# A change to a kernel

A Trainium2 kernel in raw Bass. Each change is traced through the code before it is run; then its result is given, and at the end why.

## The inputs

From the reference program:

~~~python
kernel_name = 'mk_seq_postln_d2_jaxref_r4_d9ccb4'
~~~

The reference program's inputs, by name, type and shape:

~~~text
L0_attn_x: float32 [4, 512, 512]
L0_attn_W_qkv: float32 [512, 3072]
L0_attn_W_out: float32 [2048, 512]
L0_attn_s: float32 [1, 8, 4]
L0_ffn_lut: float32 [16]
L0_ffn_gate_idx: int32 [1376, 512]
L0_ffn_up_idx: int32 [1376, 512]
L0_ffn_down_idx: int32 [512, 1376]
L1_attn_W_Q: float32 [32, 512, 64]
L1_attn_W_K: float32 [8, 512, 64]
L1_attn_W_V: float32 [8, 512, 64]
L1_attn_W_O: float32 [8, 64, 512]
L1_ffn_w_gate_up: float32 [4096, 512]
L1_ffn_w_proj: float32 [512, 2048]
~~~

## The kernel

This version passes the check below. Parts that the changes do not touch are left out, as marked.

~~~python
from contextlib import ExitStack
import concourse.bass as bass
from concourse import mybir
ALU = mybir.AluOpType
ACT = mybir.ActivationFunctionType
AX = mybir.AxisListType
F32 = mybir.dt.float32
F32R = mybir.dt.float32r
BF16 = mybir.dt.bfloat16
U16 = mybir.dt.uint16
I32 = mybir.dt.int32
P = 128
B, L, D = 4, 512, 512
KT = D // P
QT = L // P
HD = 64
SCALE = HD ** -0.5
NKV = 8
GQ = 4
NPAIR = GQ // 2
GW = (GQ + 2) * HD
# ... lines 22 to 26 left out
LUT = 16
LUT_COLS = 2 * KT * INTER + IT * D
LUT_CHUNKS = 64
LC = LUT_COLS // LUT_CHUNKS
# ... lines 31 to 45 left out
def stand(s, engine):
    engine.sem_inc(s.stood, 1)
# ... lines 48 to 54 left out
def mm3(nc, out, w, x, first=True, last=True, on_last=None):
    ins = None
    n = len(w)
    for i in range(n):
# ... lines 59 to 61 left out
        ins = nc.tensor.matmul(out, wl, xh, start=False, stop=last and i == n - 1)
    return ins
def load_and_transpose(s, xT_hi, xT_lo):
    nc = s.nc
    with ExitStack() as ctx:
        sem = lambda name: s.semaphore(ctx, name)
# ... lines 68 to 80 left out
        def _(pe):
            pe.wait_ge(ident_in, 16)
            for b in range(B):
                pe.wait_ge(x_in[b], 16)
                for kt in range(KT):
                    n = b * KT + kt
                    if n >= 2:
                        pe.wait_ge(lo_done, n - 1)
                    for t in range(QT):
                        last = nc.tensor.transpose(s.T[:, n % 2, P * t:P * (t + 1)],
                                                   s.x[:, QT * b + t, P * kt:P * (kt + 1)], s.ident[:])
                    last.then_inc(t_ready, 1)
        @block.scalar
        def _(act):
            for n in range(B * KT):
                act.wait_ge(t_ready, n + 1)
                nc.scalar.copy(xT_hi[:, n % KT, L * (n // KT):L * (n // KT + 1)],
                               s.T[:, n % 2, :]).then_inc(hi_done, 1)
        @block.vector
        def _(dve):
            for n in range(B * KT):
                cols = slice(L * (n // KT), L * (n // KT + 1))
                dve.wait_ge(hi_done, n + 1)
                nc.vector.tensor_tensor(xT_lo[:, n % KT, cols], s.T[:, n % 2, :],
                                        xT_hi[:, n % KT, cols].bitcast(F32), ALU.subtract).then_inc(lo_done, 1)
NH = B * GQ
TILES = NH * QT
UNIT = GQ * QT
T_LAG, AV_LAG, O_LAG = 7, 9, 13
SLOTS = TILES + O_LAG - 1
# ... lines 111 to 115 left out
def turn(slot):
    b, at = divmod(slot, UNIT)
# ... lines 118 to 121 left out
TURNS = {n: turn(n) for n in range(TILES) if turn(n)}
# ... lines 123 to 128 left out
def rope_at(slot, lag):
    c = TURNS.get(slot - lag)
    return c if c and c[0] in ROPE_COLS else None
def first_attention(s, xT_hi, xT_lo):
    nc = s.nc
    with ExitStack() as ctx:
        sb = lambda name, shape, dt=F32: ctx.enter_context(nc.sbuf_tensor(name, shape, dt))
        sem = lambda name: s.semaphore(ctx, name)
        raw = sb("b_raw", [P, KT * GW])
        wq = [sb(f"b_wq_{n}", [P, KT, GW], F32R) for n in ("hi", "lo")]
        wo = [sb(f"b_wo_{n}", [P, NPAIR, D], F32R) for n in ("hi", "lo")]
        q = [sb(f"b_q_{n}", [P, NPAIR, L], F32R) for n in ("hi", "lo")]
        k = [sb(f"b_k_{n}", [P, 2, L], F32R) for n in ("hi", "lo")]
        v = sb("b_v", [P, 2, QT, P], F32R)
        rope_x = sb("b_rope_x", [P, L])
        rope_s = sb("b_rope_s", [P, L])
        cos = sb("b_cos", [P, L])
        sin = sb("b_sin", [P, L])
# ... lines 147 to 153 stand in the diff
        sink_g = sb("b_sink_g", [P, GQ])
        nsink_g = sb("b_nsink_g", [P, GQ])
        mx = sb("b_mx", [P, 2, QT])
        nm = sb("b_nm", [P, 2, QT])
        rs = sb("b_rs", [P, 2, QT])
        es = sb("b_es", [P, 2, QT])
        den = sb("b_den", [P, QT])
# ... lines 161 to 168 stand in the diff
        raw_hi = sem("b_raw_hi")
        raw_lo = sem("b_raw_lo")
        m_ready = sem("b_m_ready")
        m_free = sem("b_m_free")
# ... lines 173 to 191 left out
        t_hi = sem("b_t_hi")
        t_lo = sem("b_t_lo")
        av_done = sem("b_av_done")
        o_low = sem("b_o_low")
        o_add = sem("b_o_add")
        o_hi = sem("b_o_hi")
# ... lines 198 to 211 stand in the diff
            sp.dma_start(cos[:], s.cos_d).then_inc(const_in, 16)
            sp.dma_start(sin[:], s.sin_d).then_inc(const_in, 16)
            sp.dma_start(sink[:], s.sink_d).then_inc(const_in, 16)
            sp.dma_start(lut[:], s.lut_d).then_inc(const_in, 16)
            sp.dma_start(rope_x[:, 0:2 * P], s.window_d).then_inc(const_in, 16)
            sp.dma_start(FULL_RAW, s.wqkv_d[0]).then_inc(raw_in, 16)
            with sp.Fori(0, NKV) as g:
                for n in range(CPG):
                    if n == 1:
                        sp.wait_ge(raw_lo, 2 * g + 1)
                        sp.dma_start(raw[:, 0:NPAIR * D].rearrange("p (k n) -> p k n", k=NPAIR),
                                     s.wout_d[g]).then_inc(raw_in, 16)
                    if n == 4:
# ... lines 225 to 237 stand in the diff
        @block.tensor
        def _(pe):
            pe.wait_ge(window_cast, 2)
            with pe.Fori(0, NKV) as g:
                def misc(c):
# ... lines 243 to 250 left out
                    elif c[0] == "vt":
                        pe.wait_ge(rope_in, NR * g + ROPE[("kv", b)] + 1)
                        stand(s, pe)
                        for t in range(QT):
                            last = nc.tensor.transpose(s.M[:, HD * t:HD * (t + 1)],
                                                       rope_x[HD:P, P * t:P * (t + 1)], s.ident[HD:P, HD:P])
                        last.then_inc(m_ready, 1)
# ... lines 258 to 263 left out
                def scores(m):
                    b, h, t = m // UNIT, m // QT % GQ, m % QT
# ... lines 266 to 269 left out
                    pe.wait_ge(s_free, TILES * g + max(SB, m + 1))
# ... lines 271 to 273 left out
                    lo = max(0, t - 1) * P
                    nc.tensor.matmul(s.S[:, m % SB, lo:(t + 1) * P], ident_bf[:],
                                     window[:, 2 * P - ((t + 1) * P - lo):2 * P], start=False, stop=False)
                    nc.tensor.matmul(s.S[:, m % SB, :], qh, kl, start=False, stop=False)
                    nc.tensor.matmul(s.S[:, m % SB, :], ql, kh, start=False, stop=True).then_inc(s_ready, 1)
                def transposes(m):
                    head, kt = divmod(m, QT)
                    if kt == 0:
                        pe.wait_ge(p_norm, QT * (NH * g + head + 1))
                    pe.wait_ge(t_lo, TILES * g + m + 1)
                    for t in range(QT):
                        last = nc.tensor.transpose(s.T[:, kt % 2, P * t:P * (t + 1)],
                                                   probs[:, head % 3, t, P * kt:P * (kt + 1)], s.ident[:])
                    last.then_inc(t_ready, 1)
                def values(m):
                    head, kt = divmod(m, QT)
                    if kt == 0:
                        pe.wait_ge(v_done, B * g + head // GQ + 1)
# ... lines 292 to 298 stand in the diff
                for c in FIRST_TURNS:
                    misc(c)
                for n in range(SLOTS):
                    if n < TILES:
# ... lines 303 to 305 left out
                    if 0 <= n - AV_LAG < TILES:
                        values(n - AV_LAG)
                    if 0 <= n - T_LAG < TILES:
                        transposes(n - T_LAG)
                for c in LAST_TURNS:
# ... lines 311 to 318 stand in the diff
                def times_sin(c):
                    r = rows_of(c)
                    pool.wait_ge(rope_sh, NR * g + ROPE[c] + 1)
                    nc.gpsimd.tensor_tensor(rope_s[r, :], rope_s[r, :], sin[r, :], ALU.mult).then_inc(rope_sin, 1)
                def times_cos(c):
                    r = rows_of(c)
                    pool.wait_ge(rope_sh, NR * g + ROPE[c] + 1)
                    nc.gpsimd.tensor_tensor(rope_x[r, :], rope_x[r, :], cos[r, :], ALU.mult).then_inc(rope_cos, 1)
                def rotate(c):
# ... lines 328 to 330 left out
                    nc.gpsimd.tensor_tensor(rope_x[r, :], rope_x[r, :], rope_s[r, :], ALU.add).then_inc(rope_r, 1)
                def rope_rest(c):
# ... lines 333 to 335 left out
                    pool.wait_ge(rope_hi, NR * g + ROPE[c] + 1)
                    nc.gpsimd.tensor_tensor(q[1][:, i, :], rope_x[:], q[0][:, i, :].bitcast(F32),
                                            ALU.subtract).then_inc(rope_lo, 1)
                def o_rest(p):
# ... lines 340 to 354 stand in the diff
                    rotate(c)
# ... lines 356 to 363 stand in the diff
                    head, at = divmod(n - O_LAG - 2, QT)
                    if 0 <= head < NH and at == 0 and head % 2:
                        o_rest(head // 2)
        @block.scalar
        def _(act):
            act.sem_inc(s_free, SB)
            act.wait_ge(const_in, 16 * 5)
            nc.scalar.copy(window[:], rope_x[:, 0:2 * P]).then_inc(window_cast, 1)
            nc.scalar.copy(ident_bf[:], s.ident[:]).then_inc(window_cast, 1)
            with act.Fori(0, NKV) as g:
                def rope_evacuate(c):
# ... lines 375 to 379 left out
                    nc.scalar.copy(rope_x[:], s.M[:]).then_inc(rope_in, 1)
                    act.wait_ge(rope_in, e + 1)
                    act.sem_inc(m_free, 1)
                def rope_split(c):
                    act.wait_ge(rope_r, NR * g + ROPE[c] + 1)
                    if c[0] == "kv":
                        nc.scalar.copy(k[0][HD:P, c[1] % 2, :], rope_x[0:HD, :])
                        nc.scalar.copy(k[0][0:HD, c[1] % 2, :], rope_x[0:HD, :]).then_inc(rope_hi, 1)
                    else:
                        nc.scalar.copy(q[0][:, int(c[0][1]), :], rope_x[:]).then_inc(rope_hi, 1)
                def exponentials(m):
                    head, t = divmod(m, QT)
                    act.wait_ge(nm_ready, TILES * g + m + 1)
                    nc.scalar.activation(probs[:, head % 3, t, :], s.S[:, m % SB, :], ACT.Exp, bias=nm[:, head % 2, t:t + 1],
                                         scale=SCALE, accum_out=rs[:, head % 2, t:t + 1]).then_inc(s_free, 1)
                    if t == QT - 1:
                        nc.scalar.activation(es[:, head % 2, :], nm[:, head % 2, :], ACT.Exp,
                                             bias=sink_g[:, head % GQ:head % GQ + 1]).then_inc(es_done, 1)
# ... lines 398 to 404 left out
                nc.scalar.copy(wq[0][:].rearrange("p k n -> p (k n)"), raw[:]).then_inc(raw_hi, 1)
                for c in FIRST_TURNS[0:2]:
                    rope_evacuate(c)
                    rope_split(c)
                for n in range(SLOTS + 2):
# ... lines 410 to 416 stand in the diff
                        act.wait_ge(o_lo, NPAIR * B * g + head // 2)
                        nc.scalar.copy(o32[HD * (head % 2):HD * (head % 2 + 1), :], o_bank[head % 2][HD:P, :]).then_inc(o_low, 1)
                    if 0 <= head < NH and at == 1 and head % 2:
                        act.wait_ge(o_add, NH * g + head + 3)
                        b = head // GQ
                        act.wait_ge(m_ready, NCH * g + (CHUNK[("out", b - 1, QT - 1)] + 1 if b else 0))
                        nc.scalar.copy(o[0][:, head // 2 % NPAIR, :], o32[:]).then_inc(o_hi, 1)
                    if 0 <= n - 1 < TILES:
# ... lines 425 to 427 left out
                    head, at = divmod(n - 5, QT)
                    if 0 <= head < NH and at < 2:
                        normalise(head, range(2 * at, 2 * at + 2))
                    if n == UNIT + 2:
                        act.wait_ge(raw_in, 32 * g + 32)
                        nc.scalar.copy(wo[0][:].rearrange("p k n -> p (k n)"),
                                       raw[:, 0:NPAIR * D]).then_inc(raw_hi, 1)
                    if rope_at(n, 0):
                        rope_evacuate(rope_at(n, 0))
        @block.vector
# ... lines 438 to 462 stand in the diff
                    nc.vector.reduce_max(mx[:, head % 2, t:t + 1], s.S[:, m % SB, :], AX.X).then_inc(mx_done, 1)
                    dve.wait_ge(mx_done, TILES * g + m + 1)
                    nc.vector.tensor_scalar(nm[:, head % 2, t:t + 1], mx[:, head % 2, t:t + 1], -SCALE,
                                            nsink_g[:, head % GQ:head % GQ + 1], ALU.mult, ALU.min).then_inc(nm_ready, 1)
                def denominators(head):
                    par = head % 2
                    dve.wait_ge(es_done, NH * g + head + 1)
                    nc.vector.tensor_tensor(den[:], rs[:, par, :], es[:, par, :], ALU.add).then_inc(den_done, 1)
                    dve.wait_ge(den_done, NH * g + head + 1)
                    nc.vector.reciprocal(rden[:, par, :], den[:]).then_inc(rden_done, 1)
                def rope_swap(c):
# ... lines 474 to 476 left out
                    stand(s, dve)
                    nc.vector.stream_shuffle(rope_s[r, :], rope_x[r, :], SWAP16).then_inc(rope_sh, 1)
                def keys_rest(c):
                    par = c[1] % 2
                    dve.wait_ge(rope_hi, NR * g + ROPE[c] + 1)
                    for half in range(2):
                        ins = nc.vector.tensor_tensor(k[1][HD * half:HD * (half + 1), par, :], rope_x[0:HD, :],
                                                      k[0][0:HD, par, :].bitcast(F32), ALU.subtract)
                    ins.then_inc(rope_lo, 1)
                def v_split(c):
# ... lines 487 to 492 left out
                    nc.vector.tensor_tensor(v[:, par, :, HD:P], mv, v[:, par, :, 0:HD].bitcast(F32),
                                            ALU.subtract).then_inc(v_done, 1)
                    dve.wait_ge(v_done, n + 1)
                    dve.sem_inc(m_free, 1)
                def add_output(c):
                    dve.wait_ge(m_ready, NCH * g + CHUNK[c] + 1)
                    xt = s.x[:, QT * c[1] + c[2], :]
                    nc.vector.tensor_tensor(xt, xt, s.M[:], ALU.add).then_inc(m_free, 1)
                nc.vector.tensor_copy(sink_g[:], sink[:, bass.ds(GQ * g, GQ)]).then_inc(sink_done, 1)
                nc.vector.tensor_scalar(nsink_g[:], sink[:, bass.ds(GQ * g, GQ)], -1.0, None,
                                        ALU.mult).then_inc(sink_done, 1)
                dve.wait_ge(raw_hi, 2 * g + 1)
                nc.vector.tensor_tensor(wq[1][:].rearrange("p k n -> p (k n)"), raw[:],
                                        wq[0][:].rearrange("p k n -> p (k n)").bitcast(F32),
                                        ALU.subtract).then_inc(raw_lo, 1)
                rope_swap(("q0", 0))
# ... lines 509 to 514 stand in the diff
                    if 0 <= head < NH and at == 0:
                        denominators(head)
# ... lines 517 to 526 stand in the diff
                        dve.wait_ge(o_low, NH * g + head + 1)
                        nc.vector.tensor_tensor(o32[rows, :], o_bank[head % 2][0:HD, :], o32[rows, :], ALU.add).then_inc(o_add, 1)
                    if n < TILES:
                        maximum(n)
                    if rope_at(n, 1):
                        rope_swap(rope_at(n, 1))
                    if n == UNIT + 2:
                        dve.wait_ge(raw_hi, 2 * g + 2)
                        nc.vector.tensor_tensor(wo[1][:].rearrange("p k n -> p (k n)"), raw[:, 0:NPAIR * D],
                                                wo[0][:].rearrange("p k n -> p (k n)").bitcast(F32),
                                                ALU.subtract).then_inc(raw_lo, 1)
                    c = rope_at(n, 5)
                    if c and c[0] == "kv":
                        keys_rest(c)
                    c = TURNS.get(n)
                    if c and c[0] == "vt":
# ... lines 543 to 550 stand in the diff
    def __init__(self, nc, ctx, name):
        sb = lambda n, shape, dt=F32: ctx.enter_context(nc.sbuf_tensor(f"{name}n_{n}", shape, dt))
        sem = lambda n: ctx.enter_context(nc.semaphore(f"{name}n_{n}"))
        self.stats = sb("stats", [P, QT, 6])
# ... lines 555 to 565 left out
        self.t_hi = sem("t_hi")
        self.t_lo = sem("t_lo")
def norm_vector(s, n, x_of, xn, b, dve):
# ... lines 569 to 571 left out
    for t in range(QT):
        dve.wait_ge(n.stats_done, QT * b + t + 1)
        stand(s, dve)
        nc.vector.bn_aggr(n.mv[:, t, :], n.stats[:, t, :]).then_inc(n.mv_done, 1)
    dve.wait_ge(n.mv_done, QT * b + QT)
    nc.vector.tensor_scalar(n.var[:], n.mv[:, :, 1], EPS, None, ALU.add).then_inc(n.var_done, 1)
# ... lines 578 to 580 left out
    for t in range(QT):
        nc.vector.tensor_scalar(xn[:, t, :], x_of(t), n.mv[:, t, 0:1], n.rstd[:, t:t + 1],
                                ALU.subtract, ALU.mult).then_inc(n.xn_done, 1)
# ... lines 584 to 586 left out
def transpose_tensor(s, n, xn, b, pe):
    nc = s.nc
    pe.wait_ge(n.xn_done, QT * b + QT)
    for kt in range(KT):
        if kt >= 2:
            pe.wait_ge(n.t_lo, KT * b + kt - 1)
        for t in range(QT):
            last = nc.tensor.transpose(s.T[:, kt % 2, P * t:P * (t + 1)], xn[:, t, P * kt:P * (kt + 1)], s.ident[:])
        last.then_inc(n.t_ready, 1)
def transpose_scalar(s, n, xT, b, act):
    for kt in range(KT):
        act.wait_ge(n.t_ready, KT * b + kt + 1)
        s.nc.scalar.copy(xT[0][:, kt, :], s.T[:, kt % 2, :]).then_inc(n.t_hi, 1)
def transpose_vector(s, n, xT, b, dve):
    for kt in range(KT):
        dve.wait_ge(n.t_hi, KT * b + kt + 1)
        s.nc.vector.tensor_tensor(xT[1][:, kt, :], s.T[:, kt % 2, :], xT[0][:, kt, :].bitcast(F32),
                                  ALU.subtract).then_inc(n.t_lo, 1)
def load_split(s, src, whi, wlo, rounds, cols, name):
    nc = s.nc
    with ExitStack() as ctx:
# ... lines 608 to 620 left out
        def _(act):
            for r in range(rounds):
                act.wait_ge(raw_in[r % 2], 16 * (r // 2 + 1))
                nc.scalar.copy(whi(r), raw[:, r % 2, :]).then_inc(hi_done, 1)
        @block.vector
        def _(dve):
            for r in range(rounds):
                dve.wait_ge(hi_done, r + 1)
                nc.vector.tensor_tensor(wlo(r), raw[:, r % 2, :], whi(r).bitcast(F32),
                                        ALU.subtract).then_inc(lo_done, 1)
# ... lines 631 to 633 left out
def first_ffn(s, whi, wlo):
    nc = s.nc
    gate, up, down = 0, KT * INTER, 2 * KT * INTER
    with ExitStack() as ctx:
        sb = lambda name, shape, dt=F32: ctx.enter_context(nc.sbuf_tensor(name, shape, dt))
        sem = lambda name: ctx.enter_context(nc.semaphore(name))
        n = Norm(nc, ctx, "d")
        xn = sb("d_xn", [P, QT, D])
        xT = [sb(f"d_xT_{m}", [P, KT, L], F32R) for m in ("hi", "lo")]
        silu = sb("d_silu", [P, L])
        h32 = sb("d_h32", [P, L])
        h = [sb(f"d_h_{m}", [P, 2, L], F32R) for m in ("hi", "lo")]
# ... lines 646 to 672 left out
        def _(sp):
            sp.dma_start(q_raw[:, 0, 0:P], s.blocks_d).then_inc(blocks_in, 16)
            sp.wait_ge(blocks_cast, 1)
            with sp.Fori(0, B) as b:
                for q in range(PPB):
                    sp.wait_ge(q_cast, PPB * b + q + 1)
                    sp.dma_start(q_raw[:, q % 2, :], s.wt_d[PPB * b + q]).then_inc(q_in[q % 2], 16)
                    if q >= 1:
                        sp.wait_ge(q_done, PPB * b + q + 2)
                        stand(s, sp)
                        sp.dma_start(s.wq_d[PPB * b + q - 1], q_t[:, (q - 1) % 2, :]).then_inc(q_out[(q - 1) % 2], 16)
                sp.wait_ge(q_done, PPB * b + PPB + 2)
                stand(s, sp)
# ... lines 686 to 689 left out
        def _(pe):
            pe.wait_ge(blocks_cast, 1)
            with pe.Fori(0, B) as b:
                transpose_tensor(s, n, xn, b, pe)
                def project(out, base, it):
                    w = width(it)
                    cols = [base + kt * INTER + P * it for kt in range(KT)]
                    return mm3(nc, out, [(whi[:, c:c + w], wlo[:, c:c + w]) for c in cols],
                               [(xT[0][:, kt, :], xT[1][:, kt, :]) for kt in range(KT)])
                def finish(it):
                    k, c = width(it), down + it * D
                    pe.wait_ge(h_lo, IT * b + it + 1)
                    for t in range(QT):
                        tok = slice(P * t, P * (t + 1))
                        last = mm3(nc, s.S[:, t, :], [(h[0][0:k, it % 2, tok], h[1][0:k, it % 2, tok])],
                                   [(whi[0:k, c:c + D], wlo[0:k, c:c + D])], it == 0, it == IT - 1)
                    last.then_inc(down_done, 1)
# ... lines 707 to 713 left out
                for it in range(IT):
                    w = width(it)
                    sums(pieces_of(it - 1)[0:1])
                    project(s.T[0:w, it % 2, :], gate, it).then_inc(gate_ready, 1)
# ... lines 718 to 727 left out
        def _(act):
            act.sem_inc(q_cast, 2)
            act.wait_ge(blocks_in, 16)
            nc.scalar.copy(blocks[:], q_raw[:, 0, 0:P]).then_inc(blocks_cast, 1)
            with act.Fori(0, B) as b:
                norm_scalar(s, n, b, act)
                transpose_scalar(s, n, xT, b, act)
                for it in range(IT):
                    w = width(it)
                    act.wait_ge(gate_ready, IT * b + it + 1)
                    nc.scalar.activation(silu[0:w, :], s.T[0:w, it % 2, :], ACT.Silu).then_inc(silu_done, 1)
                    act.wait_ge(h_done, IT * b + it + 1)
                    nc.scalar.copy(h[0][0:w, it % 2, :], h32[0:w, :]).then_inc(h_hi, 1)
                    for q in pieces_of(it):
                        act.wait_ge(q_in[q % 2], 16 * (PPB // 2 * b + q // 2 + 1))
                        act.wait_ge(q_done, PPB * b + q + 1)
                        nc.scalar.copy(q_w[:, q % 2, :], q_raw[:, q % 2, :])
                        nc.scalar.activation(q_abs[:, q % 2, :], q_raw[:, q % 2, :], ACT.Abs).then_inc(q_cast, 1)
        @block.vector
        def _(dve):
            dve.sem_inc(q_scaled, 1)
            dve.sem_inc(q_done, 2)
            with dve.Fori(0, B) as b:
# ... lines 751 to 753 left out
                def quantise(q):
# ... lines 755 to 758 left out
                    nc.vector.tensor_scalar(q_scale[:], s.M[:, 0:QP], 1.0 / GROUP, QUANT_MIN,
                                            ALU.mult, ALU.max).then_inc(q_scaled, 1)
                    dve.wait_ge(q_scaled, m + 2)
                    dve.wait_ge(q_out[par], 16 * (PPB // 2 * b + q // 2))
                    nc.vector.scalar_tensor_tensor(t, q_scale[:], 0.5 + 2.0 ** -9, a,
                                                   ALU.mult, ALU.is_lt).then_inc(q_step, 1)
                    dve.wait_ge(q_step, 4 * m + 1)
                    nc.vector.tensor_tensor(t, t, q_scale[:], ALU.mult).then_inc(q_step, 1)
                    dve.wait_ge(q_step, 4 * m + 2)
                    nc.vector.tensor_tensor(t, t, a, ALU.subtract).then_inc(q_step, 1)
                    dve.wait_ge(q_step, 4 * m + 3)
                    nc.vector.tensor_tensor(t, t, a, ALU.add).then_inc(q_step, 1)
                    dve.wait_ge(q_step, 4 * m + 4)
                    nc.vector.scalar_tensor_tensor(t.bitcast(U16), q_w[:, par, :].bitcast(U16), 0x8000, t.bitcast(U16),
                                                   ALU.bitwise_and, ALU.bitwise_or).then_inc(q_done, 1)
                for it in range(IT):
# ... lines 775 to 779 left out
                    nc.vector.tensor_tensor(h32[0:w, :], silu[0:w, :], s.O[0:w, :], ALU.mult).then_inc(h_done, 1)
                    dve.wait_ge(h_hi, IT * b + it + 1)
                    nc.vector.tensor_tensor(h[1][0:w, it % 2, :], h32[0:w, :], h[0][0:w, it % 2, :].bitcast(F32),
                                            ALU.subtract).then_inc(h_lo, 1)
# ... lines 784 to 786 left out
                for t in range(QT):
                    nc.vector.tensor_tensor(x_of(t), xn[:, t, :], s.S[:, t, :], ALU.add).then_inc(x_added, 1)
def load_second(s, w):
    nc = s.nc
    with ExitStack() as ctx:
# ... lines 792 to 798 left out
        slot = [0, 4, 5, 6]
        @block.sync
        def _(sp):
            blocks = [s.w_q_d[g] for g in range(GQ)] + [s.w_k_d, s.w_v_d, s.w_o_d]
# ... lines 803 to 805 left out
        def _(act):
            for i in range(4):
                if i == 0:
                    act.wait_ge(summed, GQ - 1)
                else:
                    act.wait_ge(raw_in[slot[i]], 16)
                nc.scalar.copy(w[0][:, i].rearrange("p k n -> p (k n)"), raw[:, slot[i], :]).then_inc(hi_done, 1)
        @block.vector
        def _(dve):
            dve.wait_ge(raw_in[0], 16)
            for g in range(1, GQ):
# ... lines 817 to 819 left out
                nc.vector.tensor_tensor(raw[:, 0, :], raw[:, 0, :], raw[:, g, :], ALU.add).then_inc(summed, 1)
            for i in range(4):
                dve.wait_ge(hi_done, i + 1)
                nc.vector.tensor_tensor(w[1][:, i].rearrange("p k n -> p (k n)"), raw[:, slot[i], :],
                                        w[0][:, i].rearrange("p k n -> p (k n)").bitcast(F32),
                                        ALU.subtract).then_inc(lo_done, 1)
# ... lines 826 to 831 left out
def e_misc(slot):
    j, at = divmod(slot, 2 * QT)
    what = {0: "pq", 2: "pk", 4: "pv", 7: "vt"}.get(at)
    return (what, j + 1) if what and j + 1 < E_PAIRS else None
def second_attention(s, w):
    nc = s.nc
    with ExitStack() as ctx:
        sb = lambda name, shape, dt=F32: ctx.enter_context(nc.sbuf_tensor(name, shape, dt))
        sem = lambda name: ctx.enter_context(nc.semaphore(name))
        n = Norm(nc, ctx, "e")
        xn = sb("e_xn", [P, QT, D])
        xT = [sb(f"e_xT_{m}", [P, KT, L], F32R) for m in ("hi", "lo")]
        q = [sb(f"e_q_{m}", [P, 2, L], F32R) for m in ("hi", "lo")]
        k = [sb(f"e_k_{m}", [P, 2, L], F32R) for m in ("hi", "lo")]
# ... lines 846 to 848 left out
        pT = [sb(f"e_pT_{m}", [P, QT, L], F32R) for m in ("hi", "lo")]
        o32 = sb("e_o32", [P, L])
        o = [sb(f"e_o_{m}", [P, E_PAIRS, L], F32R) for m in ("hi", "lo")]
        causal = sb("e_causal", [P, P], I32)
# ... lines 853 to 876 left out
        t_hi = sem("e_t_hi")
# ... lines 878 to 888 left out
        def _(pe):
            pe.wait_ge(consts, 5)
            with pe.Fori(0, B) as b:
                def misc(c):
# ... lines 893 to 898 left out
                    elif c[0] == "vt":
                        pe.wait_ge(vT_done, E_PAIRS * b + c[1] + 1)
                        for t in range(QT):
                            last = nc.tensor.transpose(s.M[:, P * t:P * (t + 1)], vT[:, P * t:P * (t + 1)], s.ident[:])
                        last.then_inc(m_ready, 1)
                    else:
                        i = ("pq", "pk", "pv").index(c[0])
                        cols = slice(P * c[1], P * (c[1] + 1))
                        mm3(nc, s.M[:], [(w[0][:, i, kt, cols], w[1][:, i, kt, cols]) for kt in range(KT)],
                            [(xT[0][:, kt, :], xT[1][:, kt, :]) for kt in range(KT)]).then_inc(m_ready, 1)
                def scores(m):
                    h, t = divmod(m, QT)
# ... lines 911 to 924 left out
                def transposes(m):
                    h, kt = divmod(m, QT)
                    if kt == 0:
                        pe.wait_ge(p_norm, QT * (NKV * b + h + 1))
                    pe.wait_ge(t_lo, E_TILES * b + m + 1)
                    for t in range(QT):
                        last = nc.tensor.transpose(s.T[:, kt % 2, P * t:P * (t + 1)],
                                                   probs[:, h % 2, t, P * kt:P * (kt + 1)], s.ident[:])
                    last.then_inc(t_ready, 1)
                def values(m):
                    h, kt = divmod(m, QT)
                    if kt == 0:
# ... lines 937 to 939 left out
                    for part in range(2):
                        last = nc.tensor.matmul(s.O[:], v[:, h // 2 % 2, kt, h % 2, :], pT[part][:, kt, :],
                                                start=kt + part == 0, stop=kt == QT - 1 and part == 1)
                    if kt == QT - 1:
                        last.then_inc(av_done, 1)
# ... lines 945 to 948 left out
                for slot in range(E_SLOTS):
                    if slot < E_TILES:
                        scores(slot)
                    if e_misc(slot):
                        misc(e_misc(slot))
                    if 0 <= slot - 7 < E_TILES:
                        values(slot - 7)
                    if 0 <= slot - 5 < E_TILES:
                        transposes(slot - 5)
# ... lines 958 to 960 left out
        def _(act):
            act.sem_inc(s_free, 4)
            with act.Fori(0, B) as b:
                def evacuate(c):
                    act.wait_ge(m_ready, E_NCH * b + E_TURN[c] + 1)
                    if c[0] == "pv":
                        nc.scalar.copy(vT[:], s.M[:]).then_inc(vT_done, 1)
                        act.wait_ge(vT_done, E_PAIRS * b + c[1] + 1)
                        act.sem_inc(m_free, 1)
                    else:
                        nc.scalar.copy((q if c[0] == "pq" else k)[0][:, c[1] % 2, :], s.M[:]).then_inc(q_hi, 1)
# ... lines 972 to 975 left out
                for slot in range(E_SLOTS):
                    m = slot - 6
                    if 0 <= m < E_TILES:
                        act.wait_ge(t_ready, E_TILES * b + m + 1)
                        nc.scalar.copy(pT[0][:, m % QT, :], s.T[:, m % 2, :]).then_inc(t_hi, 1)
                    h, at = divmod(slot - 11, QT)
                    if slot >= 11 and at == 0 and h < NKV:
                        act.wait_ge(av_done, NKV * b + h + 1)
                        act.wait_ge(o_lo, E_PAIRS * b + h // 2)
                        nc.scalar.copy(o32[HD * (h % 2):HD * (h % 2 + 1), :], s.O[HD:P, :]).then_inc(o_low, 1)
                    if slot >= 12 and at == 1 and h % 2 and h < NKV:
                        act.wait_ge(o_add, NKV * b + h + 1)
                        nc.scalar.copy(o[0][:, h // 2, :], o32[:]).then_inc(o_hi, 1)
# ... lines 989 to 1000 left out
        def _(dve):
            dve.sem_inc(t_lo, 2)
# ... lines 1003 to 1008 left out
            with dve.Fori(0, B) as b:
                def rest(c):
                    dve.wait_ge(m_ready, E_NCH * b + E_TURN[c] + 1)
                    if c[0] == "vt":
# ... lines 1013 to 1016 left out
                        nc.vector.tensor_tensor(v[:, par, :, :, HD:P], mv, v[:, par, :, :, 0:HD].bitcast(F32),
                                                ALU.subtract).then_inc(v_done, 1)
                        dve.wait_ge(v_done, E_PAIRS * b + c[1] + 1)
                        dve.sem_inc(m_free, 1)
                    else:
# ... lines 1022 to 1024 left out
                        nc.vector.tensor_tensor(x[1][:, c[1] % 2, :], s.M[:], x[0][:, c[1] % 2, :].bitcast(F32),
                                                ALU.subtract).then_inc(q_lo, 1)
                        dve.wait_ge(q_lo, 2 * E_PAIRS * b + i + 1)
                        dve.sem_inc(m_free, 1)
# ... lines 1029 to 1033 left out
                for slot in range(E_SLOTS):
                    m = slot - 6
                    if 0 <= m < E_TILES:
                        dve.wait_ge(t_hi, E_TILES * b + m + 1)
                        nc.vector.tensor_tensor(pT[1][:, m % QT, :], s.T[:, m % 2, :], pT[0][:, m % QT, :].bitcast(F32),
                                                ALU.subtract).then_inc(t_lo, 1)
                    h, at = divmod(slot - 11, QT)
                    if slot >= 11 and at == 0 and h < NKV:
                        rows = slice(HD * (h % 2), HD * (h % 2 + 1))
                        dve.wait_ge(o_low, NKV * b + h + 1)
                        nc.vector.tensor_tensor(o32[rows, :], s.O[0:HD, :], o32[rows, :], ALU.add).then_inc(o_add, 1)
                    m = slot
                    if m < E_TILES:
# ... lines 1047 to 1049 left out
                        nc.vector.copy_predicated(s.S[:, t, P * t:P * (t + 1)], causal[:], ignore[:]).then_inc(s_fixed, 1)
# ... lines 1051 to 1053 left out
                        nc.vector.tensor_scalar(nm[:, h % 2, t:t + 1], mx[:, h % 2, t:t + 1], -SCALE, None,
                                                ALU.mult).then_inc(nm_ready, 1)
# ... lines 1056 to 1058 left out
                    if slot >= 12 and at == 1 and (slot - 11) // QT % 2 and (slot - 11) // QT < NKV:
                        j = (slot - 11) // QT // 2
                        dve.wait_ge(o_hi, E_PAIRS * b + j + 1)
                        nc.vector.tensor_tensor(o[1][:, j, :], o32[:], o[0][:, j, :].bitcast(F32),
                                                ALU.subtract).then_inc(o_lo, 1)
# ... lines 1064 to 1094 left out
def last_ffn(s, w):
    nc = s.nc
    proj = KT * 2 * HID
    with ExitStack() as ctx:
        sb = lambda name, shape, dt=F32: ctx.enter_context(nc.sbuf_tensor(name, shape, dt))
        sem = lambda name: ctx.enter_context(nc.semaphore(name))
# ... lines 1101 to 1104 left out
        xT = [sb(f"f_xT_{m}", [P, KT, L], F32R) for m in ("hi", "lo")]
        silu = sb("f_silu", [P, L])
        h32 = sb("f_h32", [P, 2, L])
        h = [sb(f"f_h_{m}", [P, 2, L], F32R) for m in ("hi", "lo")]
# ... lines 1109 to 1138 left out
        def _(pe):
            pe.wait_ge(ones_done, 1)
            with pe.Fori(0, B) as b:
                transpose_tensor(s, n, xn, b, pe)
                def project(out, col):
                    for kt in range(KT):
                        lhs = w[:, kt * 2 * HID + col:kt * 2 * HID + col + P]
                        nc.tensor.matmul(out, lhs, xT[0][:, kt, :], start=kt == 0, stop=False)
                        last = nc.tensor.matmul(out, lhs, xT[1][:, kt, :], start=False, stop=kt == KT - 1)
                    return last
                def finish(it):
                    pe.wait_ge(h_lo, HT * b + it + 1)
                    rhs = w[:, proj + it * D:proj + (it + 1) * D]
                    for t in range(QT):
                        tok = slice(P * t, P * (t + 1))
                        nc.tensor.matmul(s.S[:, t, :], h[0][:, it % 2, tok], rhs, start=it == 0, stop=False)
                        last = nc.tensor.matmul(s.S[:, t, :], h[1][:, it % 2, tok], rhs, start=False,
# ... lines 1156 to 1168 left out
                for t in range(QT):
                    last = nc.tensor.matmul(s.M[:, 2 * t:2 * t + 2], squares[:, P * t:P * (t + 1)], ones[:],
# ... lines 1171 to 1173 left out
        def _(pool):
            with pool.Fori(0, B) as b:
                pool.wait_ge(sums_ready, b)
                for it in range(HT):
# ... lines 1178 to 1180 left out
                    ins = nc.gpsimd.tensor_tensor(out[:], h32[:, it % 2, :], h32[:, it % 2, :], ALU.mult)
# ... lines 1182 to 1227 left out
def build(nc, a, out, upto=4):
    with ExitStack() as ctx:
# ... lines 1230 to 1236 left out
        s.w32_d = nc.dram_tensor("w32", [LUT_CHUNKS, P, LC], F32).ap()
        s.wq_d = nc.dram_tensor("wq", [Q_PIECES, P, QP], BF16).ap()
        s.stood = ctx.enter_context(nc.semaphore("stood"))
        s.S = ctx.enter_context(nc.psum_tensor("S", [P, QT, L], F32))
        s.T = ctx.enter_context(nc.psum_tensor("T", [P, 2, L], F32))
        s.O = ctx.enter_context(nc.psum_tensor("O", [P, L], F32))
        s.M = ctx.enter_context(nc.psum_tensor("M", [P, L], F32))
        s.x = ctx.enter_context(nc.sbuf_tensor("x", [P, B * QT, D], F32))
        s.ident = ctx.enter_context(nc.sbuf_tensor("ident", [P, P], F32))
# ... lines 1246 to 1253 left out
                whi, wlo = (c.enter_context(nc.sbuf_tensor(f"ffn_{n}", [P, LUT_COLS], F32R)) for n in ("hi", "lo"))
# ... lines 1255 to 1262 left out
                w = [c.enter_context(nc.sbuf_tensor(f"w2_{n}", [P, 4, KT, D], F32R)) for n in ("hi", "lo")]
# ... lines 1264 to 1278 left out
def _lay_out(i):
# ... lines 1280 to 1292 left out
    idx = np.zeros((P, LUT_COLS), np.int32)
# ... lines 1294 to 1334 left out
~~~

## The check

Each version is built for the chip and then run in the instruction-level simulator with its race detector on. The run must end, and the outputs must be finite and agree with the reference within bounds. A version can fail by a data race, a semaphore race, a deadlock, NaN or inf, wrong values, a read of memory that it has not written, or a refusal by the build. The simulator fills memory that was never written with NaN and refuses most reads of bytes that still belong to an earlier tile. The race detector takes semaphore waits and drains, with what follows from them, as order. Queue order serves between TensorE's matmuls and transposes, except in the row-tile case below; on another engine it does not order a compute instruction's write after an earlier compute instruction's read, whatever the distance. It also counts as data races, when nothing orders them, two engines on one PSUM bank and 32-partition quadrant, reads included; two matmuls from different row tiles of one tiling mode into one bank and quadrant; and two Pool instructions in which different Q7 cores both read or both write the same 16 partitions, the cores being counted from each operand's start partition. A wait on an engine's compute instruction covers its earlier compute instructions. Most reads of SBUF or PSUM bytes last written under another tensor's name are refused, padding included.

## Change 1, to the kernel above

~~~diff
--- before.py
+++ after.py
@@ -147,7 +147,7 @@
         window = sb("b_window", [P, 2 * P], BF16)
         ident_bf = sb("b_ident_bf", [P, P], BF16)
         probs = sb("b_probs", [P, 3, QT, L])
-        pT = [sb(f"b_pT_{n}", [P, QT, L], F32R) for n in ("hi", "lo")]
+        pT = [sb(f"b_pT_{n}", [P, 2, L], F32R) for n in ("hi", "lo")]
         o32 = sb("b_o32", [P, L])
         o = [sb(f"b_o_{n}", [P, NPAIR, L], F32R) for n in ("hi", "lo")]
         sink = sb("b_sink", [P, NKV * GQ])
@@ -161,8 +161,13 @@
         rden = sb("b_rden", [P, 2, QT])
         lut = sb("b_lut", [P, LUT])
         idx = sb("b_idx", [P, 2, LC], I32)
-        term = sb("b_term", [P, 2, LC])
-        wacc = sb("b_wacc", [P, 2, LC])
+        lut_step = sb("b_lut_step", [P, LUT // 2])
+        bit0 = sb("b_bit0", [P, 2, LC], I32)
+        bit = {1: sb("b_bit1", [P, LC], I32), 2: sb("b_bit2", [P, LC], I32), 3: sb("b_bit3", [P, LC], I32)}
+        wsel = sb("b_wsel", [P, 2, LC])
+        odd = sb("b_odd", [P, 2, LC])
+        two = sb("b_two", [P, LC])
+        four = sb("b_four", [P, LC])
         const_in = sem("b_const_in")
         window_cast = sem("b_window_cast")
         raw_in = sem("b_raw_in")
@@ -198,14 +203,17 @@
         o_lo = sem("b_o_lo")
         idx_in = [sem(f"b_idx_in{i}") for i in range(2)]
         idx_used = [sem(f"b_idx_used{i}") for i in range(2)]
-        term_ready = sem("b_term_ready")
-        term_used = sem("b_term_used")
+        lut_diff = sem("b_lut_diff")
+        bit0_ready = sem("b_bit0_ready")
+        bit_done = sem("b_bit_done")
+        cand_ready = sem("b_cand_ready")
+        sel_done = sem("b_sel_done")
         w_stored = [sem(f"b_w_stored{i}") for i in range(2)]
         block = ctx.enter_context(nc.Block())
         o_bank = (s.O[:], s.S[:, SB, :])
         CPG = LUT_CHUNKS // NKV
-        TPC = LUT - 1
-        PER_SLOT = LUT * CPG // TILES
+        PAIRS = LUT // 2
+        SEL = PAIRS - 1
         FULL_RAW = raw[:].rearrange("p (k n) -> p k n", k=KT)
         @block.sync
         def _(sp):
@@ -225,13 +233,13 @@
                         sp.wait_ge(raw_lo, 2 * g + 2)
                         sp.dma_start(FULL_RAW, s.wqkv_d[g + 1]).then_inc(raw_in, 16)
                     if n >= 2:
-                        sp.wait_ge(term_used, 2 + TPC * (CPG * g + n - 1))
-                        sp.dma_start(s.w32_d[CPG * g + n - 2], wacc[:, n % 2, :]).then_inc(w_stored[n % 2], 16)
+                        sp.wait_ge(sel_done, SEL + SEL * (CPG * g + n - 1))
+                        sp.dma_start(s.w32_d[CPG * g + n - 2], wsel[:, n % 2, :]).then_inc(w_stored[n % 2], 16)
                     sp.wait_ge(idx_used[n % 2], CPG // 2 * g + n // 2)
                     sp.dma_start(idx[:, n % 2, :], s.idx_d[CPG * g + n]).then_inc(idx_in[n % 2], 16)
                 for n in range(CPG - 2, CPG):
-                    sp.wait_ge(term_used, 2 + TPC * (CPG * g + n + 1))
-                    sp.dma_start(s.w32_d[CPG * g + n], wacc[:, n % 2, :]).then_inc(w_stored[n % 2], 16)
+                    sp.wait_ge(sel_done, SEL + SEL * (CPG * g + n + 1))
+                    sp.dma_start(s.w32_d[CPG * g + n], wsel[:, n % 2, :]).then_inc(w_stored[n % 2], 16)
             for i in range(2):
                 sp.wait_ge(w_stored[i], 16 * (LUT_CHUNKS // 2))
             sp.wait_ge(raw_in, 16 * (2 * NKV + 1))
@@ -292,7 +300,7 @@
                         pe.wait_ge(o_add, NH * g + head + 1)
                     pe.wait_ge(t_lo, TILES * g + m + 3)
                     for part in range(2):
-                        last = nc.tensor.matmul(o_bank[head % 2], v[:, head // GQ % 2, kt, :], pT[part][:, kt, :],
+                        last = nc.tensor.matmul(o_bank[head % 2], v[:, head // GQ % 2, kt, :], pT[part][:, m % 2, :],
                                                 start=kt + part == 0, stop=kt == QT - 1 and part == 1)
                     if kt == QT - 1:
                         last.then_inc(av_done, 1)
@@ -311,8 +319,8 @@
                     misc(c)
         @block.gpsimd
         def _(pool):
-            pool.sem_inc(term_used, 2)
             pool.wait_ge(const_in, 16 * 5)
+            pool.wait_ge(lut_diff, 1)
             with pool.Fori(0, NKV) as g:
                 def rows_of(c):
                     return slice(0, HD if c[0] == "kv" else P)
@@ -340,15 +348,21 @@
                     pool.wait_ge(o_hi, NPAIR * B * g + p + 1)
                     nc.gpsimd.tensor_tensor(o[1][:, p % NPAIR, :], o32[:], o[0][:, p % NPAIR, :].bitcast(F32),
                                             ALU.subtract).then_inc(o_lo, 1)
-                def add_term(n):
-                    c, j = divmod(n, LUT)
+                def candidate(u):
+                    c, j = divmod(u, PAIRS)
+                    n = CPG * g + c
                     if j == 0:
-                        return
-                    m = c * TPC + j - 1
-                    pool.wait_ge(term_ready, TPC * CPG * g + m + 1)
-                    pool.wait_ge(term_used, TPC * CPG * g + m + 2)
-                    nc.gpsimd.tensor_tensor(wacc[:, c % 2, :], wacc[:, c % 2, :], term[:, m % 2, :],
-                                            ALU.add).then_inc(term_used, 1)
+                        pool.wait_ge(bit0_ready, n + 1)
+                        pool.wait_ge(w_stored[c % 2], 16 * (CPG // 2 * g + c // 2))
+                        out = wsel[:, c % 2, :]
+                    else:
+                        taken = {1: SEL * n + 4, 2: SEL * n + 6, 3: SEL * n + 5, 4: SEL * n + 7,
+                                 5: SEL * n + SEL + 1, 6: SEL * n + SEL + 3, 7: SEL * n + SEL + 2}
+                        pool.wait_ge(sel_done, taken[j])
+                        out = odd[:, j // 2 % 2, :] if j % 2 else four[:] if j == 4 else two[:]
+                    stand(s, pool)
+                    nc.gpsimd.tensor_scalar(out, bit0[:, c % 2, :], lut_step[:, j:j + 1], lut[:, 2 * j:2 * j + 1],
+                                            ALU.mult, ALU.add).then_inc(cand_ready, 1)
                 for c in FIRST_TURNS[0:2]:
                     times_sin(c)
                     times_cos(c)
@@ -356,8 +370,7 @@
                     rope_rest(c)
                 for n in range(SLOTS + 2):
                     if n < TILES:
-                        for i in range(PER_SLOT):
-                            add_term(PER_SLOT * n + i)
+                        candidate(n)
                     for lag, step in ((1, times_sin), (2, times_cos), (3, rotate), (4, rope_rest)):
                         if rope_at(n, lag):
                             step(rope_at(n, lag))
@@ -410,7 +423,7 @@
                     m = n - T_LAG - 1
                     if 0 <= m < TILES:
                         act.wait_ge(t_ready, TILES * g + m + 1)
-                        nc.scalar.copy(pT[0][:, m % QT, :], s.T[:, m % 2, :]).then_inc(t_hi, 1)
+                        nc.scalar.copy(pT[0][:, m % 2, :], s.T[:, m % 2, :]).then_inc(t_hi, 1)
                     head, at = divmod(n - O_LAG, QT)
                     if 0 <= head < NH and at == 0:
                         act.wait_ge(av_done, NH * g + head + 1)
@@ -438,25 +451,55 @@
         def _(dve):
             dve.sem_inc(t_lo, 2)
             dve.sem_inc(o_add, 2)
+            dve.sem_inc(sel_done, SEL)
             dve.wait_ge(const_in, 16 * 5)
+            pairs = lut[:].rearrange("p (j two) -> p j two", two=2)
+            nc.vector.tensor_tensor(lut_step[:], pairs[:, :, 1], pairs[:, :, 0], ALU.subtract).then_inc(lut_diff, 1)
             with dve.Fori(0, NKV) as g:
-                def lookup(n):
-                    c, j = divmod(n, LUT)
-                    m = c * TPC + j - 1
-                    if j == 0:
+                def take_bit(c, i):
+                    if i == 0:
                         dve.wait_ge(idx_in[c % 2], 16 * (CPG // 2 * g + c // 2 + 1))
-                        dve.wait_ge(w_stored[c % 2], 16 * (CPG // 2 * g + c // 2))
-                        out = wacc[:, c % 2, :]
-                    else:
-                        dve.wait_ge(term_used, TPC * CPG * g + m + 1)
-                        out = term[:, m % 2, :]
-                    ins = nc.vector.tensor_scalar(out, idx[:, c % 2, :], float(j), lut[:, j:j + 1],
-                                                  ALU.is_equal, ALU.mult)
-                    if j:
-                        ins.then_inc(term_ready, 1)
-                    if j == LUT - 1:
-                        dve.wait_ge(term_ready, TPC * CPG * g + m + 1)
+                    out = bit[i][:] if i else bit0[:, c % 2, :]
+                    nc.vector.tensor_scalar(out, idx[:, c % 2, :], 1 << i, None,
+                                            ALU.bitwise_and).then_inc(bit_done if i else bit0_ready, 1)
+                    if i == 3:
+                        dve.wait_ge(bit_done, 3 * (CPG * g + c) + 3)
                         dve.sem_inc(idx_used[c % 2], 1)
+                def select(c, i, into, other, order):
+                    n = CPG * g + c
+                    if i == 1:
+                        dve.wait_ge(cand_ready, PAIRS * n + {1: 2, 2: 4, 4: 6, 5: 8}[order])
+                    dve.wait_ge(bit_done, 3 * n + i)
+                    dve.wait_ge(sel_done, SEL + SEL * n + order - 1)
+                    stand(s, dve)
+                    nc.vector.copy_predicated(into, bit[i][:], other).then_inc(sel_done, 1)
+                def lookup(slot, late):
+                    c, j = divmod(slot - 1, PAIRS)
+                    w = wsel[:, c % 2, :]
+                    if (j, late) == (0, False) and 0 < c <= CPG:
+                        select(c - 1, 3, wsel[:, (c - 1) % 2, :], four[:], 7)
+                    if not 0 <= c < CPG:
+                        return
+                    if (j, late) == (0, True):
+                        take_bit(c, 1)
+                    if (j, late) == (1, False):
+                        take_bit(c, 2)
+                    if (j, late) == (1, True):
+                        select(c, 1, w, odd[:, 0, :], 1)
+                    if (j, late) == (2, False):
+                        take_bit(c, 3)
+                    if (j, late) == (3, False):
+                        select(c, 1, two[:], odd[:, 1, :], 2)
+                    if (j, late) == (3, True):
+                        select(c, 2, w, two[:], 3)
+                    if (j, late) == (4, False) and c + 1 < CPG:
+                        take_bit(c + 1, 0)
+                    if (j, late) == (5, False):
+                        select(c, 1, four[:], odd[:, 0, :], 4)
+                    if (j, late) == (7, False):
+                        select(c, 1, two[:], odd[:, 1, :], 5)
+                    if (j, late) == (7, True):
+                        select(c, 2, four[:], two[:], 6)
                 def maximum(m):
                     head, t = divmod(m, QT)
                     dve.wait_ge(s_ready, TILES * g + m + 1)
@@ -509,6 +552,7 @@
                 rope_swap(("kv", 0))
                 keys_rest(("kv", 0))
                 v_split(("vt", 0))
+                take_bit(0, 0)
                 dve.wait_ge(sink_done, 2 * g + 2)
                 for n in range(SLOTS):
                     head, at = divmod(n - 5, QT)
@@ -517,10 +561,9 @@
                     m = n - T_LAG - 1
                     if 0 <= m < TILES:
                         dve.wait_ge(t_hi, TILES * g + m + 1)
-                        nc.vector.tensor_tensor(pT[1][:, m % QT, :], s.T[:, m % 2, :], pT[0][:, m % QT, :].bitcast(F32),
+                        nc.vector.tensor_tensor(pT[1][:, m % 2, :], s.T[:, m % 2, :], pT[0][:, m % 2, :].bitcast(F32),
                                                 ALU.subtract).then_inc(t_lo, 1)
-                    if n < TILES:
-                        lookup(PER_SLOT * n)
+                    lookup(n, False)
                     head, at = divmod(n - O_LAG, QT)
                     if 0 <= head < NH and at == 0:
                         rows = slice(HD * (head % 2), HD * (head % 2 + 1))
@@ -543,8 +586,7 @@
                         v_split(c)
                     if c and c[0] == "out":
                         add_output(c)
-                    if n < TILES:
-                        lookup(PER_SLOT * n + 1)
+                    lookup(n, True)
                 for c in LAST_TURNS:
                     add_output(c)
 class Norm:
~~~

### Trace

1. Hunks in order.
   - pT: QT slots become 2, for both halves.
   - term and wacc go. lut_step, bit0 (2 slots), bit1 to bit3, wsel (2), odd (2), two and four come.
   - Semaphores: term_ready and term_used go. lut_diff, bit0_ready, bit_done, cand_ready and sel_done come. TPC and PER_SLOT give way to PAIRS=8, SEL=7.
   - SP: store waits move to sel_done, source is wsel.
   - PE values and the ACT and DVE pT writes: index m % 2.
   - Pool: wait on lut_diff; add_term becomes candidate(u), one per slot.
   - DVE: sel_done seeded with 7, lut_step computed, lookup becomes take_bit/select, called twice per slot, with take_bit(0, 0) before the loop.

2. Space. pT shrinks by 2·2·512·4 = 8192 bytes per partition. LC columns of 4 bytes: 4 slots removed, 2+3+2+2+1+1 = 11 added, so +28·LC, plus 32 for lut_step. The value of LC is not printed. Printed buffers of the old version:
   - raw 6144, wq 12288, wo 8192, q 8192, k 8192, v 4096, rope_x/rope_s/cos/sin 8192, window and ident_bf 768, probs 24576, pT 16384, o32 2048, o 8192: 107264.
   - s.x 32768, ident 512, small tiles about 370 (sink 128, lut 64, the rest).
   - xT hi and lo, [P, KT, 2048] by their indexing, 65536.
   Total about 206450 + 24·LC. The Trainium skill gives about 208 KiB usable, 212992, so the passing version implies LC ≤ 272. Then 28·272 + 32 = 7648 < 8192. The new version is no larger than the old one; closed.

3. Does ACT overwrite a pT slot that values still reads? ACT writes tile m after `act.wait_ge(t_ready, TILES * g + m + 1)`. transposes(m) is issued at slot m+7, and values(m-2) at slot (m-2)+9 = m+7, printed before transposes. The check says a wait on an engine's compute instruction covers its earlier compute instructions, so both part matmuls of m-2 are covered. Middle, m=10: slot 17 issues values(8), then transposes(10). Group border: values(63) at slot 72 precedes the next group's transposes(0); 64 is even, so parity continues. Closed.

4. Does DVE still read pT[0] of tile m-2 when ACT writes m? transposes(m) waits t_lo ≥ 64g+m+1; with seed 2, that is tiles up to m-2 subtracted. DVE's own pT[1] write follows t_hi, hence t_ready, hence values(m-2). values(m) waits m+3: seed 2 plus m+1 tiles. Closed.

5. Arithmetic. take_bit gives idx & 2^i; bit0 is 0 or 1. A candidate is bit0·(lut[2j+1]−lut[2j]) + lut[2j], the right entry up to rounding. Destinations: j=0 wsel, 1 odd0, 2 two, 3 odd1, 4 four, 5 odd0 (5//2%2=0), 6 two, 7 odd1. Selects: 1 w←odd0 by bit1; 2 two←odd1 by bit1; 3 w←two by bit2; 4 four←odd0; 5 two←odd1; 6 four←two by bit2; 7 w←four by bit3. That is the full tree of 16. Masks 2, 4, 8 are nonzero integers; the skill's page on DVE state says logical truth goes by bit pattern, so a small integer pattern is truthy.

6. Operands. bitwise_and runs I32 to I32 with an integer immediate on DVE, where raw-bit mode is exact. lut_step reads lut with step 2, both inputs at partition 0. copy_predicated has an I32 mask and fp32 data, like the causal one. Pool's tensor_scalar has only SBUF operands and two pointer scalars, both F32; I32 input is converted. Whether Pool's form has some further builder restriction, the Trainium skill does not say. No new operand is in PSUM.

7. Start values. Five constant DMAs give const_in 80; DVE waits for it before lut_step, and Pool waits `lut_diff` 1 as well. SP's first idx load waits idx_used ≥ 0, and take_bit(0,0) waits idx_in[0] ≥ 16. Pool's candidate 0 waits bit0_ready 1. No unwritten read: each select waits for its candidates (2, 4, 6, 8 for orders 1, 2, 4, 5), the others follow through sel_done.

8. Pool overwriting what DVE reads. Before chunk n, sel_done is 7+7n.
   - j=1 (odd0) needs prior order 4: 7n+4. j=2 (two) prior order 6: 7n+6. j=3 (odd1) prior order 5: 7n+5. j=4 (four) prior order 7: 7n+7.
   - j=5 needs this chunk's order 1: 7n+8. j=6 order 3: 7n+10. j=7 order 2: 7n+9.
   All match `taken`. For n=0 the seed 7 passes j=1..4. wsel at j=0 waits for w_stored 16·(4g+c//2), all earlier stores of that parity. Closed.

9. DVE overwriting its own reads, which queue order does not protect. bit1 of chunk c is written at slot 8c+1 late. The select of order 7 for c-1, issued in the same slot earlier, waits sel_done for order 6, covering order 5 (bit1) and order 6 (bit2). bit3 is written at slot 8c+3; order 7 of c-1 read it, and order 1 of c at slot 8c+2 late waited 7+7n, which includes that order 7. Across groups, order 7 of chunk 7 runs at slot 65 (c=8, `0 < c <= CPG`), below SLOTS=76. Closed.

10. bit0 slots. take_bit(c+1, 0) at slot 8c+5 overwrites the slot of chunk c-1, whose last Pool read is candidate 7; order 5 of c-1 waited cand_ready 8(n-1)+8. take_bit(0,0) of a new group overwrites chunk 6's slot, also waited for. idx is released after `bit_done` 3n+3, which covers the earlier bit0 read. SP's reload wait 4g+n//2 matches.

11. Select chains: order 3 waits two selects of the chunk, so `two` is final; order 6 waits five; order 7 waits six and bit_done 3n+3. SP stores chunk n-2 at 7+7(8g+n-1), exactly its order 7; the tail waits likewise. sel_done has one incrementing engine, as have cand_ready, bit_done and bit0_ready.

12. Circular wait? DVE slot 8c+2 late needs Pool slot 8c+1; slot 8c+4 needs 8c+3; slot 8c+6 needs 8c+5; slot 8c+8 needs 8c+7. Pool slot 8c+4 needs DVE slot 8c+1; 8c+5 needs 8c+2; 8c+6 needs 8c+4; 8c+2 needs 8c late. Every wait points to an earlier slot. Pool's rope steps at lag 1 need DVE's rope_swap of the same slot, behind DVE waits on Pool's earlier slot only. SP: idx 2 is loaded after chunk 0's order 7 (DVE slot 9) and needed at slot 13. At n=4 SP waits raw_lo 2g+2, given at DVE slot 18; idx 4 is needed at slot 29, and Pool's slot 24 needs only the store of chunk 1, issued before that wait. No cycle.

13. Pool neighbours: candidates span 128 partitions from partition 0 and read nothing Pool wrote; consecutive outputs differ in buffer. No core crosses into another's partitions.

14. Every count agrees. The riskiest new access is ACT's write into the two-slot pT, closed by values preceding transposes in the same slot under the t_ready wait; next is Pool's reuse of odd, two and four, closed by `taken`. What remains open is small: builder acceptance of Pool's tensor_scalar with an I32 input. The forecast is that the version passes.

Verdict before the run: it passes the check (chance of passing: 88 in 100).

### Result

The version passed the check.

## Why change 1 passed

A near version deadlocked:

~~~text
DeadlockException: Deadlock detected!
simulate(): machine quiescent with 18 timeline(s) still parked — deadlock:
  Core 0: DVE waits for an instruction of its own.
  The program has branches, so an instruction said to be still to come may never run.
  Core 0: DVE is stuck at I-10070 (FusedRegOps, just before kernel.py:475): b_bit_done (Sem148) is 24 and must be >= 27. DVE I-3337 (TensorScalarPtr, kernel.py:463) adds 1 on each pass of its loop, and DVE is stuck in that loop at I-10070; 23 more instructions would add to it.
  Core 0: SP is stuck at I-9984 (FusedRegOps, just before kernel.py:230): b_raw_lo (Sem113) is 2 and must be >= 3. DVE I-3280 (TensorTensor, kernel.py:
~~~

From that version to this one:

~~~diff
--- before.py
+++ after.py
@@ -477,5 +477,5 @@
                     c, j = divmod(slot - 1, PAIRS)
                     w = wsel[:, c % 2, :]
-                    if (j, late) == (0, False) and c > 0:
+                    if (j, late) == (0, False) and 0 < c <= CPG:
                         select(c - 1, 3, wsel[:, (c - 1) % 2, :], four[:], 7)
                     if not 0 <= c < CPG:
~~~

The weakest spot is the end of the slot loop. `SLOTS = TILES + O_LAG - 1` is 76, while the eight chunks fill 64 slots. The last select of chunk 7 belongs at slot 65, where `divmod(slot - 1, PAIRS)` gives c=8, j=0. The next j=0 is slot 73, with c=9, and no chunk 8 exists. `0 < c <= CPG` admits the first and rejects the second.

The near version had `c > 0`. This select call stands before `if not 0 <= c < CPG`, so that return could not stop it. At slot 73 it called `select(c - 1, 3, ...)` with chunk 8. In group 0, `dve.wait_ge(bit_done, 3 * n + i)` then asks for 3·8+3 = 27. Eight chunks with three counted bits each give 24, the values in the message. The remaining increments come from DVE's own later instructions, behind this wait.

SP's second wait fits: `b_raw_lo` is 2 and SP needs 3, the `2 * g + 1` of g=1, which DVE never reaches. The deciding rule is the code's own count; the message confirms it.

Elsewhere the two-slot `pT` holds because values(m-2) precedes transposes(m) on TensorE, and ACT waits on the latter through `t_ready`. Pool's reuse of `odd`, `two` and `four` holds through `taken`.

On a chip. No chip run of this version is shown, and a pass in the simulator leaves that open.

The trace in hindsight. The forecast was right. Steps 3, 8 and 9 carry it. Step 9 reached slot 65 and quoted `0 < c <= CPG`, but no step tested slot 73, where the upper bound matters. Step 12's "Every wait points to an earlier slot" is true of the candidate and select waits between Pool and DVE listed there, yet it was not shown for slots 66 to 75.

Step 2 is false in "small tiles about 370": the printed ones sum to 400 bytes, giving LC ≤ 271; the space finding stands.

Step 5 rested on a guess: the page's truthiness rule concerns logical ALU operations, not `copy_predicated`. Step 6 left open whether the builder accepts Pool's `tensor_scalar` with an I32 input. The pass settles both for the build and simulator only.

To carry over. When per-chunk work is driven from a slot loop longer than the chunks, and a trailing step for the previous chunk stands before the range check, evaluate its guard at every tail slot that matches its phase. Compare the count it would wait for with all the increments that group issues.
